# A change to a kernel

A Trainium2 kernel in raw Bass. Each change is traced through the code before it is run; then its result is given, and at the end why.

## The inputs

From the reference program:

~~~python
kernel_name = 'mk_recurrent_d2_jaxref_r8_695a0a'
~~~

The reference program's inputs, by name, type and shape:

~~~text
L0_attn_x: float32 [8, 512, 128]
L0_attn_Wq: float32 [128, 128]
L0_attn_Wk: float32 [128, 128]
L0_attn_Wv: float32 [128, 128]
L0_attn_Wo: float32 [128, 128]
L0_attn_bo: float32 [128]
L0_attn_gamma: float32 [128]
L0_attn_beta: float32 [128]
L0_ffn_router_w: float32 [8, 128]
L0_ffn_w1: float32 [8, 512, 128]
L0_ffn_b1: float32 [8, 512]
L0_ffn_w2: float32 [8, 128, 512]
L0_ffn_b2: float32 [8, 128]
L1_attn_Wqkv: float32 [384, 128]
L1_attn_bqkv: float32 [384]
L1_attn_Wd: float32 [128, 128]
L1_attn_bd: float32 [128]
L1_ffn_w_g: float32 [128, 8]
L1_ffn_c_fc: float32 [8, 128, 512]
L1_ffn_c_proj: float32 [8, 512, 128]
~~~

## The kernel

This version passes the check below. Parts that the changes do not touch are left out, as marked.

~~~python
from contextlib import ExitStack
from itertools import count
import concourse.bass as bass
import numpy as np
from concourse import mybir
P = 128
B, L, D = 8, 512, 128
T = B * L
NT = T // P
LT = L // P
E, H = 8, 512
HC = H // P
NH = 16
HD = D // NH
BH = B * NH
CAP = 1280
SUB = 32
NSUB = P // SUB
TURN = 16
TILES = (2, 2, 3, 3)
NSLOT = NH // 2
K_PARTS = (0, 1, 2, 0, 1, 0)
Q_PARTS = (0, 0, 0, 1, 1, 2)
ROWS = len(K_PARTS) * HD
PAD = P // 2 - ROWS
EPS = 1e-5
BIG = -2.0 ** 100
F32 = mybir.dt.float32
BF16 = mybir.dt.bfloat16
F32R = mybir.dt.float32r
U32 = mybir.dt.uint32
I32 = mybir.dt.int32
ALU = mybir.AluOpType
ACT = mybir.ActivationFunctionType
AX_X = mybir.AxisListType.X
TS = 256
NTL = (2 * T + E * (TS - 1)) // TS
ROW = 132
STEPS = T // TS
SPARE = 13
SENDS = 40
N_SET = -(-E * CAP // P // SPARE) + -(-2 * NT // SPARE)
STAGES = count()
class Chain:
    def __init__(self, eng, sem):
        self.eng, self.sem, self.n = eng, sem, 0
    def __call__(self, ins):
        self.n += 1
        ins.then_inc(self.sem, 1)
        self.eng.wait_ge(self.sem, self.n)
def tensors(nc, ctx):
    sems, stage = [], next(STAGES)
    def sb(name, shape, dt=F32):
        return ctx.enter_context(nc.sbuf_tensor(name, shape, dt))
    def sem(name):
        sems.append(nc.alloc_semaphore(f"{name}_{stage}"))
        return sems[-1]
    def clear():
        if sems:
            nc.clear_and_free_semaphores(sems)
            nc.all_engine_barrier()
    ctx.callback(clear)
    return sb, sem
def normalise(nc, name, x_dram, x, xn, xnT, wg, ident, bank, loads=None, prepare=None):
    G = LT
    with ExitStack() as ctx:
        sb, sem = tensors(nc, ctx)
        stats = sb(name + "stats", [P, NT, 6])
        mv = sb(name + "mv", [P, NT, 2])
        rstd = sb(name + "rstd", [P, NT])
# ... lines 71 to 88 left out
        def _(dve):
            link = Chain(dve, dve_done)
            def statistics(g):
                s = slice(g * G, (g + 1) * G)
# ... lines 93 to 101 left out
            def scale(g):
                dve.wait_ge(std_ready, g + 1)
                s = slice(g * G, (g + 1) * G)
# ... lines 105 to 115 left out
        def _(pe):
# ... lines 117 to 120 left out
            for g in range(B):
# ... lines 122 to 124 left out
                for t in range(G):
                    last = nc.tensor.transpose(bank[g % 2][:, t * P:(t + 1) * P], xn[:, g * G + t, :], ident[:, :])
# ... lines 127 to 131 left out
        def _(act):
# ... lines 133 to 136 left out
            for g in range(B):
# ... lines 138 to 140 left out
                nc.scalar.copy(xnT[:, g * L:(g + 1) * L], bank[g % 2][:, :]).then_inc(copied, 1)
def linear_attention(nc, xn, xnT, s, rows, mv, rstd, wk, wqv, wo, w_in, ident, bank, send, blank_second):
    with ExitStack() as ctx:
        sb, sem = tensors(nc, ctx)
# ... lines 145 to 166 left out
        def _(pe):
# ... lines 168 to 180 left out
            def turn_k(b):
# ... lines 182 to 184 left out
                for t in range(LT):
                    last = nc.tensor.transpose(ps_kT[:, t * P:(t + 1) * P], ek[:, t * P:(t + 1) * P], ident[:, :])
                last.then_inc(k_turned, 1)
            def turn_q(b):
# ... lines 189 to 191 left out
                for t in range(LT):
                    last = nc.tensor.transpose(ps_qT[:, t * P:(t + 1) * P], eq[:, t, :], ident[:, :])
# ... lines 194 to 222 left out
        def _(act):
            for b in range(B):
# ... lines 225 to 235 left out
                for i in range(2):
                    last = nc.scalar.copy(v[:, 2 * i:2 * i + 2, :],
# ... lines 238 to 250 left out
                nc.scalar.copy(eqT[:, :], ps_qT[:, :]).then_inc(q_copied, 1)
# ... lines 252 to 254 left out
        def _(dve):
            link = Chain(dve, dve_done)
            def row(i):
                return rows[:, i:i + 1, :].broadcast_to([P, LT, D])
# ... lines 259 to 268 left out
            def keys(b):
# ... lines 270 to 277 left out
            keys(0)
            for b in range(B):
# ... lines 280 to 292 left out
                if b + 1 < B:
                    keys(b + 1)
# ... lines 295 to 312 left out
def route(nc, name, capacity, rows, slot, wt, eid, const, bank, loads=None):
    with ExitStack() as ctx:
        sb, sem = tensors(nc, ctx)
# ... lines 316 to 324 left out
        tiles, last_tile, first = sb(name + "tiles", [P, E]), sb(name + "last_tile", [P, E]), sb(name + "first", [P, E])
# ... lines 326 to 331 left out
        steps, tile_no = const["steps"], const["tile_no"]
# ... lines 333 to 339 left out
        def _(pool):
            for k in range(2):
                nc.gpsimd.memset(rows[k][:, :, D + 1:ROW], 0.0)
                nc.gpsimd.iota(rows[k][:, :, D:D + 1].bitcast(I32).rearrange("p t a -> p (t a)"), [[P, NT]], base=k * T,
# ... lines 344 to 351 left out
        def _(act):
            act.wait_ge(gap_ready, 1)
            nc.scalar.activation(gap[:, :], gap[:, :], ACT.Exp).then_inc(gap_exp, 1)
            for h in range(2):
                ts = slice(h * NT // 2, (h + 1) * NT // 2)
                nc.scalar.copy(rows[1][:, ts, 0:D], rows[0][:, ts, 0:D])
        @block.vector
        def _(dve):
# ... lines 360 to 387 left out
            if capacity is None:
                link(nc.vector.tensor_tensor(more[:, :, :], steps[:, :].rearrange("p (a j) -> p a j", a=1).broadcast_to([P, E, STEPS]),
                                             place[:, 1, :, NT - 1:NT].broadcast_to([P, E, STEPS]), ALU.is_lt))
                link(nc.vector.tensor_reduce(tiles[:, :], more[:, :, :], AX_X, ALU.add))
                link(nc.vector.tensor_tensor_scan(last_tile[:, :], ones[:, 0:E], tiles[:, :], 0.0, ALU.mult, ALU.add))
                link(nc.vector.tensor_tensor(first[:, :], last_tile[:, :], tiles[:, :], ALU.subtract))
# ... lines 394 to 422 left out
def send_rows(nc, pool, rows, slot, rows_dram, rows_set, n_set, sent, which):
    pool.wait_ge(rows_set, 16 * n_set)
    for k, t in (divmod(n, NT) for n in which):
        nc.gpsimd.indirect_dma_start(rows_dram, bass.IndirectOffsetOnAxis(slot[:, k, t:t + 1], 0),
                                     rows[k][:, t, :], None).then_inc(sent, 16)
    if which.stop == 2 * NT:
        pool.wait_ge(sent, 16 * 2 * NT)
def routed_experts(nc, name, eid, rows_dram, o_dram, w1_dram, w2_dram, b1_dram, b2_dram, ident, bank, big, finish):
    NB, NO = 6, 4
    s, lrows, mv, rstd = finish
    with ExitStack() as ctx:
        sb, sem = tensors(nc, ctx)
# ... lines 435 to 466 left out
        def _(pe):
            def turn(i):
# ... lines 469 to 471 left out
                for j in range(2):
                    last = nc.tensor.transpose(bank[i % 2][:, j * P:(j + 1) * P], xt[i % NB][:, j, 0:D], ident[:, :])
                last.then_inc(turned, 1)
            def up(i):
# ... lines 476 to 479 left out
                for hc in range(HC):
                    nc.tensor.matmul(big[1 + i % 2][:, hc * TS:(hc + 1) * TS], w1[i % NB][:, hc * P:(hc + 1) * P], xT[i % 2][:, :],
# ... lines 482 to 500 left out
        def _(act):
            for i in range(NTL):
# ... lines 503 to 505 left out
                for hc in range(HC):
                    act.wait_ge(up_mm, HC * i + 2 * (hc // 2) + 2)
                    nc.scalar.activation(h[i % 2][:, hc, :], big[1 + i % 2][:, hc * TS:(hc + 1) * TS], ACT.Gelu,
# ... lines 509 to 552 left out
def combine_rows(nc, name, x, s, wt, o_dram, out_dram, stored, wait):
    with ExitStack() as ctx:
        sb, sem = tensors(nc, ctx)
# ... lines 556 to 558 left out
        scaled, summed, silu_done, prod_done, done = (sem(name + "scaled"), sem(name + "summed"), sem(name + "silu"),
                                                      sem(name + "prod"), sem(name + "done"))
        block = ctx.enter_context(nc.Block())
        @block.sync
        def _(sp):
# ... lines 564 to 567 left out
            for b in range(B):
                sp.wait_ge(done, b + 1)
# ... lines 570 to 574 left out
        def _(dve):
# ... lines 576 to 581 left out
            def close(b):
                ts = slice(b * LT, (b + 1) * LT)
# ... lines 584 to 586 left out
                nc.vector.tensor_tensor(x[:, ts, :], g[:, b % 2, :, :], x[:, ts, :], ALU.add).then_inc(done, 1)
# ... lines 588 to 593 left out
        def _(act):
# ... lines 595 to 600 left out
            for b in range(B):
# ... lines 602 to 604 left out
                if b >= 2:
                    act.wait_ge(done, b - 1)
                nc.scalar.activation(g[:, b % 2, :, :], r[1][:, b * LT:(b + 1) * LT, :], ACT.Silu).then_inc(silu_done, 1)
class ExpertSteps:
# ... lines 609 to 611 left out
    def __init__(self, nc, sb, sem, rows_dram, o_dram, w1_dram, w2_dram, ident, turn_bank, up_banks, down_bank):
        self.nc, self.ident = nc, ident
# ... lines 614 to 638 left out
    def turn(self, pe, k):
# ... lines 640 to 642 left out
        for j in range(2):
            last = self.nc.tensor.transpose(self.turn_bank[:, j * P:(j + 1) * P], self.xt[k % self.NX][:, j, 0:D], self.ident[:, :])
# ... lines 645 to 666 left out
    def keep_turned(self, act, k):
# ... lines 668 to 670 left out
        self.nc.scalar.copy(self.xT[:, :], self.turn_bank[:, 0:TS]).then_inc(self.xT_done, 1)
# ... lines 672 to 678 left out
    def keep_out(self, act, k):
# ... lines 680 to 682 left out
        self.nc.scalar.copy(self.o[k % self.NO][:, :, :].rearrange("p j d -> p (j d)"), self.down_bank[:, 0:2 * D]).then_inc(self.o_done, 1)
# ... lines 684 to 697 left out
def project_qkv(nc, xnT, wT, wsT, bias, rot, w_in, bank, k_stack, q_stack, vT_dram, send):
    with ExitStack() as ctx:
        sb, sem = tensors(nc, ctx)
# ... lines 701 to 715 left out
        def _(sp):
            def stack_parts(b0, b1):
                for i, (stack, parts) in enumerate(((q_stack, Q_PARTS), (k_stack, K_PARTS))):
                    sp.wait_ge(split_done, 2 * (b1 - 1) + i + 1)
                    for term, p in enumerate(parts):
                        for hh in range(2):
                            sp.dma_start(stack[b0:b1, hh, term * HD:(term + 1) * HD].rearrange("b d s t -> (d s) b t"),
                                         split[64 * hh:64 * hh + 64, i, b0:b1, p, :]).then_inc(stacked, 16)
            for n in range(B // 2):
# ... lines 725 to 728 left out
                sp.dma_start(vT_dram[:, 2 * n * L:(2 * n + 2) * L], v[:, n % 2, :, :].rearrange("p b t -> p (b t)")).then_inc(v_out[n % 2], 16)
# ... lines 730 to 748 left out
        def _(act):
            act.wait_ge(w_in, 64)
            for b in range(B):
                n = b // 2
                for i in range(2):
                    act.wait_ge(rotated, 2 * b + i + 1)
                    nc.scalar.copy(split[:, i, b, 0, :], qk[:, i, b % 2, :]).then_inc(hi_done, 1)
# ... lines 756 to 759 left out
                for i in range(2):
                    act.wait_ge(rest_done, 2 * b + i + 1)
                    nc.scalar.copy(split[:, i, b, 1, :], rest[:, i, b % 2, :]).then_inc(mid_done, 1)
# ... lines 763 to 781 left out
            for b in range(B):
                rotate(b, 0)
                rotate(b, 1)
                if b:
                    lowest(b - 1)
                for i in range(2):
                    dve.wait_ge(hi_done, 2 * b + i + 1)
                    nc.vector.tensor_tensor(rest[:, i, b % 2, :], qk[:, i, b % 2, :], split[:, i, b, 0, :],
                                            ALU.subtract).then_inc(rest_done, 1)
            lowest(B - 1)
def solve_attention(nc, A, Apos, Ed, rows_dram, o_dram, send_rest, w, k_stack, q_stack, vT_dram, max_dram):
    bank, big, ident = w["bank"], w["big"], w["ident"]
    with ExitStack() as ctx:
        sb, sem = tensors(nc, ctx)
        probs = sb("Kst_Pn", [P, NSLOT * L])
        assert SUB * P == NSLOT * L
        Kst = [probs[:, i * NSLOT * L // 2:(i + 1) * NSLOT * L // 2].bitcast(BF16).rearrange("p (s t) -> p s t", s=NSLOT)
               for i in range(2)]
        Pn = probs[:, :].rearrange("p (q k) -> p q k", k=SUB)
        Qmax = [sb(f"Qmax{i}", [P, NH, P], BF16) for i in range(2)]
        Qexp = [sb(f"Qexp{i}", [P, NH, P], BF16) for i in range(2)]
        Eoff = sb("Eoff", [P, 4, 3, 2, P])
        RT = sb("RT", [P, NSUB, SUB, SUB])
        rZ = sb("rZ", [P, P])
        before = sb("before", [P, SUB, SUB])
        prod = sb("prod", [P, HD, SUB])
        later, term = sb("later", [P, HD, SUB]), sb("later_term", [P, HD, SUB])
        mx = sb("mx", [P, 2, BH])
        mxp = sb("mxp", [P, 3, BH], BF16)
        mxT = sb("mxT", [P, 3, P], BF16)
        masks = sb("masks", [P, 2, P], BF16)
        identb = sb("identb", [P, P], BF16)
        one = sb("one", [P, 32])
        c_in = sem("solve_c_in")
        steps = ExpertSteps(nc, sb, sem, rows_dram, o_dram, w["L1_ffn_c_fc"], w["L1_ffn_c_proj"], ident, bank[2], bank[3:5], bank[5])
        with nc.Block() as block:
            @block.sync
            def _(sp):
                sp.dma_start(RT[:, 0, 0:8, :].rearrange("p (a t) q -> p a (t q)", a=2), w["masks"]).then_inc(c_in, 16)
                for i in range(2):
                    steps.load_expert(sp, i)
            @block.vector
            def _(dve):
                nc.vector.tensor_copy(identb[:, :], ident[:, :])
                nc.vector.memset(Qmax[1][:, :, :], 0.0)
                dve.wait_ge(c_in, 16)
                nc.vector.tensor_copy(masks[:, :, :], RT[:, 0, 0:8, :].rearrange("p (a t) q -> p a (t q)", a=2))
            @block.gpsimd
            def _(pool):
                nc.gpsimd.memset(Qmax[0][:, :, :], 0.0)
        for I in range(-1, LT):
            attend(nc, I, A, vT_dram, ident, Kst, Qmax, Qexp, k_stack, q_stack, max_dram, mx, mxp, mxT,
                   masks, identb, Ed, Eoff, Apos, one, RT, bank, big, send_rest)
            if I >= 0:
                solve_block(nc, I, Ed, RT, before, rZ, Pn, prod, later, term, A, Apos, ident, bank, big[3], steps)
def attend(nc, I, A, vT_dram, ident, Kst, Qmax, Qexp, k_stack, q_stack, max_dram, mx, mxp, mxT, masks,
           identb, Ed, Eoff, Apos, one, RT, bank, big, send_rest):
    now, ahead = I >= 0, I + 1 < LT
    scale = float(HD) ** -0.5
    n_loads = 2 * (2 * now + ahead)
    keys_now, keys_ahead = (I + 1) * P, (I + 2) * P
    keys = keys_ahead if ahead else keys_now
    with ExitStack() as ctx:
        sb, sem = tensors(nc, ctx)
        keys_in = [[sem(f"keys_in{i}_{half}") for half in range(2)] for i in range(2)]
        queries_in = [sem(f"queries_in{i}") for i in range(2)]
        max_mm, max_done, exp_mm, exp_done = sem("max_mm"), sem("max_done"), sem("exp_mm"), sem("exp_done")
        sum_mm, sum_read, v_in = sem("sum_mm"), sem("sum_read"), sem("v_in")
        parts_done, max_turned, max_copied, max_out = sem("parts"), sem("max_turned"), sem("max_copied"), sem("max_out")
        one_cleared = sem("one_cleared")
        block = ctx.enter_context(nc.Block())
        per_bank = L // keys_ahead if ahead else 1
        max_banks = (bank[4], bank[5], bank[7])
        n_max = NH // per_bank
        n_big = 2 if ahead else 3
        if I < 0:
            @block.gpsimd
            def _(pool):
                for i in range(2):
                    nc.gpsimd.memset(Qexp[i][:, :, :], 0.0)
                nc.gpsimd.memset(Apos[:, :], 1.0)
                nc.gpsimd.memset(one[:, :], 0.0).then_inc(one_cleared, 1)
                pool.wait_ge(one_cleared, 1)
                nc.gpsimd.memset(one[:, HD:HD + 1], 1.0)
                send_rest(pool)
        @block.sync
        def _(sp):
            def free(b, pairs):
                if b >= 0 and now:
                    sp.wait_ge(exp_mm, NSLOT * b + pairs)
                if b >= 0 and ahead:
                    sp.wait_ge(max_mm, n_max * b + n_max * pairs // NSLOT)
            def load_keys(b, half):
                slots = slice(half * NSLOT // 2, (half + 1) * NSLOT // 2)
                sp.dma_start(Kst[b % 2][:, slots, 0:keys],
                             k_stack[b, :, :, slots, 0:keys].rearrange("h r s t -> (h r) s t")).then_inc(keys_in[b % 2][half], 16)
            def load_queries(b):
                for hh in range(2):
                    r = slice(64 * hh, 64 * hh + ROWS)
                    if now:
                        sp.dma_start(Qexp[b % 2][r, hh::2, :], q_stack[b, hh, :, :, I * P:keys_now]).then_inc(queries_in[b % 2], 16)
                        sp.dma_start(Qexp[b % 2][64 * hh + ROWS:64 * hh + ROWS + 3, hh::2, :],
                                     max_dram[b, hh].rearrange("s p q -> p s q")).then_inc(queries_in[b % 2], 16)
                    if ahead:
                        sp.dma_start(Qmax[b % 2][r, hh::2, :],
                                     q_stack[b, hh, :, :, keys_now:keys_ahead]).then_inc(queries_in[b % 2], 16)
            for b in range(B):
                free(b - 2, NSLOT // 2)
                load_keys(b, 0)
                free(b - 2, NSLOT)
                load_queries(b)
                load_keys(b, 1)
            if now:
                heads = vT_dram.rearrange("(u g d) (b t) -> g b u d t", g=4, d=HD, b=B)
                for g in range(4):
                    for b in range(B):
                        sp.dma_start(A[SUB * g + LT * b:SUB * g + LT * (b + 1), :, I * P:keys_now],
                                     heads[g, b, :, :, I * P:keys_now]).then_inc(v_in, 16)
                sp.wait_ge(v_in, 16 * 4 * B)
            if ahead:
                sp.wait_ge(max_copied, 1)
                sp.dma_start(max_dram.rearrange("b h s p q -> (b h s) p q"), mxT[:, :, :]).then_inc(max_out, 16)
                sp.wait_ge(max_out, 16)
        @block.tensor
        def _(pe):
            def exp_logits(b, s):
                n = b * NSLOT + s
                if n >= n_big:
                    pe.wait_ge(exp_done, n - n_big + 1)
                for J in range(I + 1):
                    out = big[n % n_big][:, J * 2 * P:(J + 1) * 2 * P]
                    last = nc.tensor.matmul(out, Kst[b % 2][:, s, J * P:(J + 1) * P], Qexp[b % 2][:, 2 * s:2 * s + 2, :],
                                            start=True, stop=(J < I), skip_group_check=True)
                last = nc.tensor.matmul(out, identb[:, :], masks[:, 1:2, :].broadcast_to([P, 2, P]), start=False,
                                        stop=True, skip_group_check=True)
                last.then_inc(exp_mm, 1)
            def max_logits(b, n):
                m = b * n_max + n
                out = max_banks[m % 3]
                if m >= 3:
                    pe.wait_ge(max_done, m - 2)
                diagonal = out[:, 0:per_bank * keys_ahead].rearrange("p (h t) -> p h t", h=per_bank)[:, :, keys_now:keys_ahead]
                nc.tensor.matmul(diagonal, identb[:, :], masks[:, 0:1, :].broadcast_to([P, per_bank, P]), start=True,
                                 stop=False, skip_group_check=True)
                for j in range(per_bank):
                    h = n * per_bank + j
                    last = nc.tensor.matmul(out[:, j * keys_ahead:(j + 1) * keys_ahead], Qmax[b % 2][:, h, :],
                                            Kst[b % 2][:, h // 2, 0:keys_ahead], start=False, stop=(j == per_bank - 1),
                                            skip_group_check=True)
                last.then_inc(max_mm, 1)
            def sums(b, u):
                n = b * NSLOT + 2 * u
                pe.wait_ge(exp_done, n + 2)
                if u == 0 and b >= 1:
                    pe.wait_ge(sum_read, b)
                for J in range(I, -1, -1):
                    for g in range(4):
                        bh = b * NH + 4 * u + g
                        row = (J * BH + bh) * (HD + 1)
                        last = nc.tensor.matmul(bank[6][32 * g:32 * g + 32, u * P:(u + 1) * P],
                                                one[:, :] if J == I else Apos[:, row:row + 32],
                                                Ed[:, SUB * g + LT * b + u, :] if J == I else Eoff[:, (n + g // 2) % 4, J, g % 2, :],
                                                start=(J == I), stop=(J == 0), skip_group_check=True)
                last.then_inc(sum_mm, 1)
            for b in range(B):
                for s in range(NSLOT):
                    if s == 0:
                        pe.wait_ge(queries_in[b % 2], 16 * n_loads * (b // 2 + 1))
                    if s % (NSLOT // 2) == 0:
                        pe.wait_ge(keys_in[b % 2][2 * s // NSLOT], 16 * (b // 2 + 1))
                    if now:
                        exp_logits(b, s)
                    for n in range(n_max * s // NSLOT, n_max * (s + 1) // NSLOT if ahead else 0):
                        max_logits(b, n)
                    if now and s % 2 == n_big - 2 and (b or s > 1):
                        sums(*divmod(b * LT + s // 2 - 1, LT))
            if now:
                sums(B - 1, LT - 1)
                turn_probs(nc, Ed, ident, bank[0], 0)
            if ahead:
                pe.wait_ge(parts_done, 5)
                for i in range(3):
                    last = nc.tensor.transpose(bank[4][:, :].bitcast(BF16)[:, i * P:(i + 1) * P], mxp[:, i, :], identb[:, :])
                last.then_inc(max_turned, 1)
        @block.scalar
        def _(act):
            for n in range(B * NSLOT if now else 0):
                b, s = divmod(n, NSLOT)
                act.wait_ge(exp_mm, n + 1)
                if I:
                    if n >= 4:
                        act.wait_ge(sum_mm, n // 2 - 1)
                    nc.scalar.activation(Eoff[:, n % 4, 0:I, :, :].rearrange("p j h q -> p (j h q)"),
                                         big[n % n_big][:, 0:I * 2 * P], ACT.Exp, scale=scale)
                nc.scalar.activation(Ed[:, :, :].rearrange("p (g t) q -> p g t q", g=4)[:, 2 * (n % 2):2 * (n % 2) + 2, n // 2, :],
                                     big[n % n_big][:, I * 2 * P:(I + 1) * 2 * P].rearrange("p (j q) -> p j q", j=2),
                                     ACT.Exp, scale=scale).then_inc(exp_done, 1)
        @block.vector
        def _(dve):
            for b in range(B):
                if ahead:
                    cols = mx[:, 0, b * NH:(b + 1) * NH].rearrange("p (j s) -> p s j", j=2)
                    for n in range(n_max):
                        m = b * n_max + n
                        dve.wait_ge(max_mm, m + 1)
                        h = n * per_bank
                        out = cols[:, h // 2, h % 2:h % 2 + 1] if per_bank == 1 else cols[:, h // 2:(h + per_bank) // 2, :]
                        logits = max_banks[m % 3][:, 0:per_bank * keys_ahead]
                        if per_bank > 1:
                            logits = logits.rearrange("p (s j t) -> p s j t", j=2, t=keys_ahead)
                        nc.vector.tensor_reduce(out, logits, AX_X, ALU.max, negate=True).then_inc(max_done, 1)
                if now:
                    dve.wait_ge(sum_mm, LT * (b + 1))
                    nc.vector.tensor_copy(RT[:, :, LT * b:LT * (b + 1), :].rearrange("p c u q -> p u c q"),
                                          bank[6][:, :].rearrange("p (u c q) -> p u c q", u=LT, c=NSUB)).then_inc(sum_read, 1)
            if ahead:
                link = Chain(dve, parts_done)
                dve.wait_ge(max_done, B * n_max)
                link(nc.vector.tensor_copy(mxp[:, 0, :], mx[:, 0, :]))
                link(nc.vector.tensor_tensor(mx[:, 1, :], mx[:, 0, :], mxp[:, 0, :], ALU.subtract))
                link(nc.vector.tensor_copy(mxp[:, 1, :], mx[:, 1, :]))
                link(nc.vector.tensor_tensor(mx[:, 0, :], mx[:, 1, :], mxp[:, 1, :], ALU.subtract))
                link(nc.vector.tensor_copy(mxp[:, 2, :], mx[:, 0, :]))
                dve.wait_ge(max_turned, 1)
                nc.vector.tensor_copy(mxT[:, :, :].rearrange("p a q -> p (a q)"),
                                      bank[4][:, :].bitcast(BF16)[:, 0:3 * P]).then_inc(max_copied, 1)
def turn_probs(nc, Ed, ident, out, g):
    ks = slice(g * TURN // SUB * SUB, (g * TURN // SUB + 1) * SUB)
    for i in range(TURN):
        last = nc.tensor.transpose(out[:, i * SUB:(i + 1) * SUB], Ed[ks, :, g * TURN + i], ident[ks, ks])
    return last
def solve_block(nc, I, Ed, RT, before, rZ, Pn, prod, later, term, A, Apos, ident, bank, wide, steps):
    k0 = I * steps.N // LT
    tiles = [range(k0 + sum(TILES[:c]), k0 + sum(TILES[:c + 1])) for c in range(NSUB)]
    per_sub = SUB // TURN
    ops = 4 * (SUB - 1)
    half = 4 * P
    with ExitStack() as ctx:
        sb, sem = tensors(nc, ctx)
        own_done, base_done = sem("own_done"), sem("base_done")
        probs_turned, probs_in = sem("probs_turned"), sem("probs_in")
        row_done, rows_turned, act_kept, dve_kept = sem("row_done"), sem("rows_turned"), sem("act_kept"), sem("dve_kept")
        later_mm = sem("later_mm")
        block = ctx.enter_context(nc.Block())
        t0 = I * P
        rows = Apos[:, I * BH * (HD + 1):(I + 1) * BH * (HD + 1)].rearrange("p (t g d) -> p d g t", g=4, d=HD + 1)
        @block.sync
        def _(sp):
            for k in range(tiles[0].start, tiles[-1].stop):
                if k % steps.PER_EXPERT == 0 and k >= 2 * steps.PER_EXPERT:
                    steps.load_expert(sp, k // steps.PER_EXPERT)
                steps.load_rows(sp, k)
        @block.tensor
        def _(pe):
            def turn_next(c):
                for g in range(per_sub * c, per_sub * (c + 1)):
                    if g >= 2:
                        pe.wait_ge(probs_in, g - 1)
                    turn_probs(nc, Ed, ident, bank[g % 2], g).then_inc(probs_turned, 1)
            def turn_rows(c):
                pe.wait_ge(row_done, ops * (c + 1))
                for d in range(HD):
                    last = nc.tensor.transpose(wide[0:(c + 1) * SUB, d * P:(d + 1) * P], A[:, d, t0:t0 + (c + 1) * SUB], ident[:, :])
                    if d % 4 == 3:
                        last.then_inc(rows_turned, 1)
            def later_sums(c):
                pe.wait_ge(act_kept, c)
                pe.wait_ge(dve_kept, c)
                for t in range(SUB):
                    for g in range(4):
                        row = (I * BH + 4 * t + g) * (HD + 1)
                        last = nc.tensor.matmul(wide[SUB * g:SUB * (g + 1), t * HD:(t + 1) * HD],
                                                Ed[0:c * SUB, SUB * g + t, c * SUB:(c + 1) * SUB], Apos[0:c * SUB, row:row + HD],
                                                start=True, stop=True, skip_group_check=True)
                last.then_inc(later_mm, 1)
            turn_probs(nc, Ed, ident, bank[1], 1).then_inc(probs_turned, 1)
            for c in range(NSUB):
                if c + 1 < NSUB:
                    turn_next(c + 1)
                for k in tiles[c]:
                    if k == tiles[0].start:
                        steps.turn(pe, k)
                    steps.up(pe, k)
                    if k + 1 < tiles[-1].stop:
                        steps.turn(pe, k + 1)
                    steps.down(pe, k)
                turn_rows(c)
                if c + 1 < NSUB:
                    later_sums(c + 1)
        @block.scalar
        def _(act):
            for c in range(NSUB):
                for k in tiles[c]:
                    if k == tiles[0].start:
                        steps.keep_turned(act, k)
                    steps.gelu(act, k)
                    if k + 1 < tiles[-1].stop:
                        steps.keep_turned(act, k + 1)
                    steps.keep_out(act, k)
                ks = slice(c * SUB, (c + 1) * SUB)
                act.wait_ge(rows_turned, 2 * c + 1)
                nc.scalar.copy(rows[ks, 0:4, :, :], wide[ks, 0:half].rearrange("p (d g t) -> p d g t", d=4, g=4)).then_inc(act_kept, 1)
        @block.gpsimd
        def _(pool):
            for c in range(NSUB):
                ts = slice(t0 + c * SUB, t0 + (c + 1) * SUB)
                first = c * SUB * SUB
                diag = Pn.rearrange("p q k -> p (q k)")[:, first:first + (SUB - 1) * (SUB + 1) + 1:SUB + 1]
                pool.wait_ge(probs_in, per_sub * (c + 1))
                nc.gpsimd.tensor_tensor(A[:, :, ts], A[:, :, ts], diag.rearrange("p (a i) -> p a i", a=1).broadcast_to([P, HD, SUB]),
                                        ALU.mult).then_inc(own_done, 1)
                pool.wait_ge(own_done, 2 * c + 1)
                nc.gpsimd.memset(diag, 1.0).then_inc(own_done, 1)
                for k in tiles[c]:
                    steps.send(pool, k)
            if I == LT - 1:
                steps.wait_sent(pool)
        @block.vector
        def _(dve):
            base = Chain(dve, base_done)
            def add_term(c, sums):
                qs = slice(c * SUB, (c + 1) * SUB)
                ts = slice(t0 + c * SUB, t0 + (c + 1) * SUB)
                base(nc.vector.tensor_tensor(term[:, :, :], sums,
                                             rZ[:, qs].rearrange("p (a q) -> p a q", a=1).broadcast_to([P, HD, SUB]), ALU.mult))
                dve.wait_ge(own_done, 2 * c + 1)
                base(nc.vector.tensor_tensor(A[:, :, ts], A[:, :, ts], term[:, :, :], ALU.add))
            def turn_before(c):
                base(nc.vector.transpose(before[:, :, :], RT[:, c, :, :].rearrange("p t q -> p q t")))
                base(nc.vector.reciprocal(rZ[:, c * SUB:(c + 1) * SUB], before[:, :, HD]))
            def scale_probs(c):
                for g in range(per_sub * c, per_sub * (c + 1)):
                    gs = slice(g * TURN, (g + 1) * TURN)
                    if g:
                        dve.wait_ge(probs_turned, g)
                    nc.vector.tensor_tensor(Pn[:, gs, :], bank[g % 2][:, 0:TURN * SUB].rearrange("p (q k) -> p q k", k=SUB),
                                            rZ[:, gs].rearrange("p (q a) -> p q a", a=1).broadcast_to([P, TURN, SUB]),
                                            ALU.mult).then_inc(probs_in, 1)
            def add_before(c):
                add_term(c, before[:, :, 0:HD].rearrange("p q d -> p d q"))
                if c + 1 < NSUB:
                    turn_before(c + 1)
            def keep_rows(c):
                ks = slice(c * SUB, (c + 1) * SUB)
                dve.wait_ge(rows_turned, 2 * c + 2)
                nc.vector.tensor_copy(rows[ks, 4:8, :, :], wide[ks, half:2 * half].rearrange("p (d g t) -> p d g t", d=4, g=4)).then_inc(dve_kept, 1)
            def add_later(c):
                dve.wait_ge(later_mm, c)
                base(nc.vector.transpose(later[:, :, :], wide[:, 0:SUB * HD].rearrange("p (t d) -> p d t", d=HD)))
                add_term(c, later[:, :, :])
            turn_before(0)
            for c in range(NSUB):
                scale_probs(c)
                if c:
                    keep_rows(c - 1)
                add_before(c)
                if c:
                    add_later(c)
                dve.wait_ge(own_done, 2 * c + 2)
                k0 = t0 + c * SUB
                for r in range(1, SUB):
                    n = ops * c + 4 * (r - 1)
                    for i in range(2):
                        if r > 1:
                            dve.wait_ge(row_done, n - 1 + i)
                        ds = slice(i * HD // 2, (i + 1) * HD // 2)
                        nc.vector.tensor_tensor(prod[:, ds, 0:r + 1], A[:, ds, k0:k0 + r + 1],
                                                Pn[:, c * SUB + r:c * SUB + r + 1, 0:r + 1].broadcast_to([P, HD // 2, r + 1]),
                                                ALU.mult).then_inc(row_done, 1)
                    for i in range(2):
                        dve.wait_ge(row_done, n + 1 + i)
                        ds = slice(i * HD // 2, (i + 1) * HD // 2)
                        nc.vector.tensor_reduce(A[:, ds, k0 + r], prod[:, ds, 0:r + 1], AX_X, ALU.add).then_inc(row_done, 1)
            keep_rows(NSUB - 1)
def project_and_combine(nc, x, x_dram, s, w, Apos, wt, o_dram, out_dram, stored):
    bank, ident = w["bank"], w["ident"]
    with ExitStack() as ctx:
        sb, sem = tensors(nc, ctx)
        wdT, bd, aT = sb("wdT", [P, D]), sb("bd", [P, D]), sb("aT", [P, T])
        rows = sb("rows_b", [P, 2, LT, P])
        r = [sb(f"last_r{k}", [P, NT, D]) for k in range(2)]
        g = sb("last_g", [P, 2, LT, D])
        w_in, picked = sem("wd_in"), sem("picked")
        in_sems = [sem(f"last_in{b}") for b in range(B)]
        turned, copied, mm, read = sem("a_turned"), sem("a_copied"), sem("wd_mm"), sem("wd_read")
        scaled, summed, silu_done, prod_done, done = (sem("last_scaled"), sem("last_summed"), sem("last_silu"),
                                                      sem("last_prod"), sem("last_done"))
        block = ctx.enter_context(nc.Block())
        @block.sync
        def _(sp):
            sp.dma_start(wdT[:, :], w["wdT"]).then_inc(w_in, 16)
            sp.dma_start(bd[:, :], w["bd"].rearrange("(a d) -> a d", a=1).broadcast_to([P, D])).then_inc(w_in, 16)
            for b in range(B):
                ts = slice(b * LT, (b + 1) * LT)
                for k in range(2):
                    sp.dma_start(r[k][:, ts, :],
                                 o_dram[k * T + b * L:k * T + (b + 1) * L].rearrange("(t p) d -> p t d", p=P)).then_inc(in_sems[b], 16)
                sp.dma_start(x[:, ts, :], x_dram[b].rearrange("(t p) d -> p t d", p=P)).then_inc(in_sems[b], 16)
            for b in range(B):
                sp.wait_ge(done, b + 1)
# ... lines 1182 to 1185 left out
        def _(pool):
            for b in range(B):
# ... lines 1188 to 1191 left out
                nc.gpsimd.tensor_copy(rows[:, b % 2, :, :].rearrange("p i (h d) -> p i h d", h=NH),
                                      Apos[:, 0:LT * BH * (HD + 1)].rearrange("p (i b h d) -> p b i h d", i=LT, b=B, h=NH)[:, b, :, :, 0:HD]
                                      ).then_inc(picked, 1)
        @block.tensor
        def _(pe):
# ... lines 1197 to 1205 left out
            for b in range(B):
# ... lines 1207 to 1209 left out
                for i in range(LT):
                    last = nc.tensor.transpose(bank[2 + b % 2][:, i * P:(i + 1) * P], rows[:, b % 2, i, :], ident[:, :])
# ... lines 1212 to 1216 left out
        def _(act):
            def gate_value(b):
                act.wait_ge(summed, b + 1)
                if b >= 2:
                    act.wait_ge(done, b - 1)
                nc.scalar.activation(g[:, b % 2, :, :], r[1][:, b * LT:(b + 1) * LT, :], ACT.Silu).then_inc(silu_done, 1)
            for b in range(B):
                act.wait_ge(turned, b + 1)
                nc.scalar.copy(aT[:, b * L:(b + 1) * L], bank[2 + b % 2][:, :]).then_inc(copied, 1)
# ... lines 1226 to 1233 left out
        def _(dve):
            def close(b):
                ts = slice(b * LT, (b + 1) * LT)
# ... lines 1237 to 1240 left out
                nc.vector.tensor_tensor(x[:, ts, :], g[:, b % 2, :, :], x[:, ts, :], ALU.add).then_inc(done, 1)
# ... lines 1242 to 1255 left out
def program(nc, w, cst, out):
    with ExitStack() as ctx:
        sb, sem = tensors(nc, ctx)
        big = [ctx.enter_context(nc.psum_tensor(f"banks{i}", [P, 1024], F32)) for i in range(4)]
        bank = [big[i // 2][:, (i % 2) * 512:(i % 2 + 1) * 512] for i in range(8)]
        rows_dram = nc.dram_tensor("rows_dram", (NTL * TS, ROW), F32).ap()
        o_dram = nc.dram_tensor("o_dram", (2 * T + SPARE * P, D), F32).ap()
        const = {n: sb(n + "_c", list(cst[n].shape)) for n in ("ident", "upper", "ones", "iota8")}
        made = {"spare": sb("spare_c", [P, 1]), "steps": sb("steps_c", [P, STEPS]), "tile_no": sb("tile_no_c", [P, NTL])}
        wg = [sb(f"wg{i}", [P, E]) for i in range(2)]
        c_in = sem("const_in")
        with nc.Block() as block:
# ... lines 1268 to 1275 left out
            def _(pool):
                nc.gpsimd.iota(made["steps"][:, :], [[TS, STEPS]], base=0, channel_multiplier=0, allow_small_or_imprecise_dtypes=True)
                nc.gpsimd.iota(made["spare"][:, :], [[0, 1]], base=E * CAP, channel_multiplier=1, allow_small_or_imprecise_dtypes=True)
                nc.gpsimd.iota(made["tile_no"][:, :], [[1, NTL]], base=0, channel_multiplier=0, allow_small_or_imprecise_dtypes=True)
        ident = const["ident"]
# ... lines 1281 to 1284 left out
        Ed = sb("Ed", [P, BH * P])
        xr1 = [Ed[:, k * NT * ROW:(k + 1) * NT * ROW].rearrange("p (t c) -> p t c", c=ROW) for k in range(2)]
        xnT1 = Ed[:, 2 * NT * ROW:2 * NT * ROW + T]
        x_dram = nc.dram_tensor("x_dram", (B, L, D), F32).ap()
        vT_dram = nc.dram_tensor("vT_dram", (P, T), F32).ap()
        k_stack = nc.dram_tensor("k_stack", (B, 2, ROWS + PAD, NSLOT, L), BF16).ap()
        q_stack = nc.dram_tensor("q_stack", (B, 2, ROWS, NSLOT, L), BF16).ap()
        max_dram = nc.dram_tensor("max_dram", (B, 2, NSLOT, 3, P), BF16).ap()
        more = {**w, **cst, "bank": bank, "big": big, "ident": ident}
        with ExitStack() as second:
            with ExitStack() as layer:
# ... lines 1296 to 1300 left out
                pad = sb("pad", [PAD, NSLOT * L], BF16)
# ... lines 1302 to 1304 left out
                rows, mv, rstd = sb("rows", [P, 3, D]), sb("ymv", [P, NT, 2]), sb("yrstd", [P, NT])
                with ExitStack() as part:
# ... lines 1307 to 1310 left out
                    def attention_weights(sp):
                        for dst, n in ((wk[:, :], "Wk"), (wqv[:, 0, :], "Wq"), (wqv[:, 1, :], "Wv"), (wo[:, :], "Wo")):
                            sp.dma_start(dst, w["L0_attn_" + n]).then_inc(w_in, 16)
                        for i, n in enumerate(("bo", "gamma", "beta")):
                            sp.dma_start(rows[:, i, :],
# ... lines 1316 to 1320 left out
                    def blank_second(sp):
                        sp.wait_ge(pad_set, 1)
                        for b in range(B):
                            sp.dma_start(k_stack[b, :, ROWS:].rearrange("h r s t -> r h (s t)"),
                                         pad[:, :].rearrange("p (a q) -> p a q", a=1).broadcast_to([PAD, 2, NSLOT * L])).then_inc(pad_out, 16)
# ... lines 1326 to 1339 left out
                    normalise(nc, "n0_", w["L0_attn_x"], x, xn, xnT, wg[0], ident, bank, attention_weights, blank_rows)
                    route(nc, "g0_", None, xr, slot, wt, eid, {**const, **made}, bank)
                    linear_attention(nc, xn, xnT, s, rows, mv, rstd, wk, wqv, wo, w_in, ident, bank,
                                     lambda pool: send_rows(nc, pool, xr, slot, rows_dram, rows_set, 6, sent, range(2 * NT)), blank_second)
                routed_experts(nc, "e0_", eid, rows_dram, o_dram, w["L0_w1T"], w["L0_w2T"], w["L0_b1T"], w["L0_ffn_b2"],
                               ident, bank, big, (s, rows, mv, rstd))
# ... lines 1346 to 1350 left out
                normalise(nc, "n1_", None, x, xr1[0][:, :, 0:D], xnT1, wg[1], ident, bank, wait_stored)
            with ExitStack() as part:
# ... lines 1353 to 1362 left out
                project_qkv(nc, xnT1, wT, wsT, bias, rot, w_in, bank, k_stack, q_stack, vT_dram,
                            lambda pool: send_rows(nc, pool, xr1, slot1, rows1_dram, rows1_set, N_SET, sent1, range(SENDS)))
        Apos = ctx.enter_context(nc.sbuf_tensor("Apos", [P, (LT * BH) * (HD + 1) + 32], F32))
        with ExitStack() as layer:
            sb, _ = tensors(nc, layer)
            A = sb("A", [P, HD, L])
            solve_attention(nc, A, Apos, Ed[:, :].rearrange("p (l q) -> p l q", q=P), rows1_dram, o1_dram,
                            lambda pool: send_rows(nc, pool, xr1, slot1, rows1_dram, rows1_set, N_SET, sent1, range(SENDS, 2 * NT)), more, k_stack, q_stack, vT_dram, max_dram)
        with ExitStack() as layer:
# ... lines 1372 to 1374 left out
            project_and_combine(nc, x, x_dram, s, more, Apos, wt1, o1_dram, out, out_stored)
def _layouts(a):
# ... lines 1377 to 1384 left out
    order = np.arange(D).reshape(NSLOT, 2, HD).transpose(1, 2, 0)
    swap = order[:, [1, 0, *range(2, HD)]].ravel()
# ... lines 1387 to 1395 left out
def _constants():
    i = np.arange(P)
    t = np.arange(L, dtype=np.float32)
    rot = np.zeros((2, HD, NSLOT, 2, L), np.float32)
    rot[:, :, :, 0], rot[:, :2, :, 0] = 1.0, np.cos(t)
    rot[:, 0, :, 1], rot[:, 1, :, 1] = -np.sin(t), np.sin(t)
    later = np.where(i[None, :] > i[:, None], BIG, 0.0)
    return {
        "rot": rot.reshape(P, 2, L),
        "masks": np.stack([later, later.T], axis=1).astype(np.float32),
        "ident": np.eye(P, dtype=np.float32),
# ... lines 1407 to 1429 left out
~~~

## The check

Each version is built for the chip and then run in the instruction-level simulator with its race detector on. The run must end, and the outputs must be finite and agree with the reference within bounds. A version can fail by a data race, a semaphore race, a deadlock, NaN or inf, wrong values, a read of memory that it has not written, or a refusal by the build. The simulator fills memory that was never written with NaN and refuses most reads of bytes that still belong to an earlier tile.

## Change 1, to the kernel above

~~~diff
--- before.py
+++ after.py
@@ -17,6 +17,7 @@
 SUB = 32
 NSUB = P // SUB
 TURN = 16
+FIRST = 5
 TILES = (2, 2, 3, 3)
 NSLOT = NH // 2
 K_PARTS = (0, 1, 2, 0, 1, 0)
@@ -1015,7 +1016,6 @@
     tiles = [range(k0 + sum(TILES[:c]), k0 + sum(TILES[:c + 1])) for c in range(NSUB)]
     per_sub = SUB // TURN
     ops = 4 * (SUB - 1)
-    half = 4 * P
     with ExitStack() as ctx:
         sb, sem = tensors(nc, ctx)
         own_done, base_done = sem("own_done"), sem("base_done")
@@ -1042,7 +1042,7 @@
                 pe.wait_ge(row_done, ops * (c + 1))
                 for d in range(HD):
                     last = nc.tensor.transpose(wide[0:(c + 1) * SUB, d * P:(d + 1) * P], A[:, d, t0:t0 + (c + 1) * SUB], ident[:, :])
-                    if d % 4 == 3:
+                    if d in (FIRST - 1, HD - 1):
                         last.then_inc(rows_turned, 1)
             def later_sums(c):
                 pe.wait_ge(act_kept, c)
@@ -1080,7 +1080,7 @@
                     steps.keep_out(act, k)
                 ks = slice(c * SUB, (c + 1) * SUB)
                 act.wait_ge(rows_turned, 2 * c + 1)
-                nc.scalar.copy(rows[ks, 0:4, :, :], wide[ks, 0:half].rearrange("p (d g t) -> p d g t", d=4, g=4)).then_inc(act_kept, 1)
+                nc.scalar.copy(rows[ks, 0:FIRST, :, :], wide[ks, 0:FIRST * P].rearrange("p (d g t) -> p d g t", d=FIRST, g=4)).then_inc(act_kept, 1)
         @block.gpsimd
         def _(pool):
             for c in range(NSUB):
@@ -1124,7 +1124,7 @@
             def keep_rows(c):
                 ks = slice(c * SUB, (c + 1) * SUB)
                 dve.wait_ge(rows_turned, 2 * c + 2)
-                nc.vector.tensor_copy(rows[ks, 4:8, :, :], wide[ks, half:2 * half].rearrange("p (d g t) -> p d g t", d=4, g=4)).then_inc(dve_kept, 1)
+                nc.vector.tensor_copy(rows[ks, FIRST:HD, :, :], wide[ks, FIRST * P:HD * P].rearrange("p (d g t) -> p d g t", g=4, t=SUB)).then_inc(dve_kept, 1)
             def add_later(c):
                 dve.wait_ge(later_mm, c)
                 base(nc.vector.transpose(later[:, :, :], wide[:, 0:SUB * HD].rearrange("p (t d) -> p d t", d=HD)))
~~~

### Trace

1. Hunks in order.
   - A constant `FIRST = 5` is added.
   - `half = 4 * P` is removed from `solve_block`.
   - In `turn_rows`, the `rows_turned` increments move from d = 3 and 7 to d = 4 and 7.
   - The scalar copy now covers `rows[ks, 0:5]` from `wide[ks, 0:640]`.
   - `keep_rows` now covers `rows[ks, 5:8]` from `wide[ks, 640:1024]`.
   - Semaphores involved: `rows_turned`, `act_kept`, `dve_kept`. PSUM: `wide`, which is `big[3]`.

2. Removed name. The printed body of `solve_block` uses `half` only in the two replaced copies. `half` in `attend` is a separate loop variable and parameter. No dangling reference remains in the printed lines.

3. Semaphore counts. HD = 128 // 16 = 8, so `d in (FIRST - 1, HD - 1)` is d in (4, 7), two increments per c. Totals are 2 after c = 0, 4 after c = 1 and 8 after c = 3. ACT waits for 2c+1 (1, 3, 5, 7) and DVE for 2c+2 (2, 4, 6, 8). Every count is reached, all from the same engine in order, so neither a hang nor an ambiguous wait arises.

4. Shapes. ACT: 640 = 5·4·32, so t = 32, matching `rows[ks, 0:5, :, :]` as [32, 5, 4, 32]. DVE: 384 columns with g = 4 and t = SUB = 32 give d = 3, matching 5:8. Together they cover d = 0..7 once, and d = 8, the column of ones, stays untouched. Values land where `later_sums` expects them. Both operands are fp32 PSUM reads into SBUF, which ACT and DVE may do.

5. Data coverage. ACT's columns 0:640 are the outputs of d = 0..4, and its increment rides on the d = 4 transpose. Matmuls complete in program order, so all five are written when the wait passes. At byte level nothing is read early.

6. Bank layout of `wide`. `big` tensors are [P, 1024] fp32, 4 KiB per partition, so each holds two 2 KiB banks. `bank = [big[i // 2][:, (i % 2) * 512:...` makes `wide` columns 0:512 bank 6 and 512:1024 bank 7. Transpose d writes `wide[0:(c + 1) * SUB, d * P:(d + 1) * P]`: d = 0..3 fall in bank 6 and d = 4..7 in bank 7. The old split at column 512 lay exactly on the boundary. The new one at 640 lies 128 columns inside bank 7.

7. Does anything keep ACT out of bank 7 while PE still writes it? First trip, c = 0: PE finishes d = 4, `rows_turned` becomes 1, and PE goes straight on to d = 5, 6, 7 at columns 640:1024, partitions 0:32, with no wait between them. ACT passes `act.wait_ge(rows_turned, 1)` and reads `wide[0:32, 0:640]`, whose last 128 columns are in bank 7, quadrant 0. Middle trip, c = 2: PE writes partitions 0:96 and ACT reads 64:96, sharing quadrant 2. Last, c = 3: PE writes 0:128 and ACT reads 96:128, sharing quadrant 3. Nothing orders ACT's read against d = 5..7. The Trainium skill's PSUM page says two engines on one bank and quadrant at once raise a collision even at disjoint columns, so disjoint addresses do not close this.

8. ACT against DVE. `keep_rows(c)` waits only for `rows_turned` 2c+2, not for `act_kept`. It reads `wide[ks, 640:1024]`, bank 7, the same quadrant as ACT's columns 512:640. The same page counts read against read as a collision. This is a second unordered pair, met after step 7's pair.

9. Later overwrites. `later_sums(c+1)` waits for `act_kept` and `dve_kept` to reach c+1 before writing `wide`, columns 0:256, and before reading `Apos`. The next `turn_rows` comes behind those waits in PE order. After c = 3 the block ends. These remain ordered.

10. Care for bank granularity elsewhere: in `routed_experts`, `act.wait_ge(up_mm, HC * i + 2 * (hc // 2) + 2)` holds ACT until both 256-column halves of a bank are written. That fits bank-level ordering being needed, and the changed split breaks it here.

11. Weighing. Indices, counts, shapes and values are sound. The fault is the missing order between the ACT copy and PE's d = 5..7 in bank 7, first met in the I = 0, c = 0 trip. The ACT/DVE pair follows. The numbers could still come out right if only byte overlap were examined, but the check names PSUM bank conflicts. The forecast is a data race of the bank-conflict kind.

Verdict before the run: it fails with a data race (chance of passing: 7 in 100).

### Result

The version failed with a data race.

~~~text
PsumBankConflict: PSUM bank conflict (core 0): Activation READ(banks3) and the earlier PE WRITE(banks3) both use PSUM bank 7, partitions 0-31, and nothing orders them: the earlier instruction is PE instruction #1610 and engine Activation is only synchronized with PE instructions through #1607.
Prior Instruction I-7652 :  PE Matmult out=[dt.float32@banks3_set+896:[[1024, 32], [1, 128]]] in=[dt.float32@ident_c_set:[[128, 128], [1, 128]], dt.float32@A_set+3584:[[4096, 128], [1, 32]]] start_tensor_calc=True stop_tensor_calc=True is_transpose=True tile_size=(128, 32) tile_position=(0, 0)  update:S[rows_turned_16]++1
Current Instruction I-8334 : ACT TensorCopy wait:S[rows_turned_16]>=1 out=[dt.float32@Apos_set:[[4640, 32], [1, 5], [9, 4], [36, 32]]] in=[dt.float32@banks3_set:[[1024, 32], [1, 640]]]  update:S[act_kept_16]++1
~~~

## Trying a fix

Step 7 found it: offset 896 is d = 7, PE #1610, while ACT's `rows_turned` >= 1 reaches only #1607, d = 4; both use bank 7. Step 8's ACT/DVE pair also needs order. ACT must wait for d = 7, and DVE for ACT's copy.

~~~diff
--- before.py
+++ after.py
@@ -1080,5 +1080,5 @@
                     steps.keep_out(act, k)
                 ks = slice(c * SUB, (c + 1) * SUB)
-                act.wait_ge(rows_turned, 2 * c + 1)
+                act.wait_ge(rows_turned, 2 * c + 2)
                 nc.scalar.copy(rows[ks, 0:FIRST, :, :], wide[ks, 0:FIRST * P].rearrange("p (d g t) -> p d g t", d=FIRST, g=4)).then_inc(act_kept, 1)
         @block.gpsimd
@@ -1125,4 +1125,5 @@
                 ks = slice(c * SUB, (c + 1) * SUB)
                 dve.wait_ge(rows_turned, 2 * c + 2)
+                dve.wait_ge(act_kept, c + 1)
                 nc.vector.tensor_copy(rows[ks, FIRST:HD, :, :], wide[ks, FIRST * P:HD * P].rearrange("p (d g t) -> p d g t", g=4, t=SUB)).then_inc(dve_kept, 1)
             def add_later(c):
~~~

Count 2c+2 puts ACT's read behind all eight transposes, and `act_kept` >= c+1 puts DVE's bank 7 read behind ACT's copy. The 5/3 split stays. The new wait closes no cycle in the printed lines: ACT's copy c needs PE's `turn_rows(c)`, which never needs `keep_rows(c)`. Later increments follow the counted ones on the same engine. The remaining risk is an expert-step dependency in left-out lines. Chance of passing: 93 in 100.

The patched version passed the check.

The run confirms that the two waits together end the conflict; the patched version was not run on a chip. Neither wait was tested alone, so the need for the `act_kept` wait rests on the code. The patch cures the fault and keeps the 5/3 split. It gives up two overlaps: ACT's copy with d = 5..7, and ACT's copy with DVE's. No wait now uses the d = 4 increment by itself.

## Why change 1 failed

The deciding rule goes by bank and partitions, not by bytes; it is in the message and in the Trainium skill's PSUM page. Before the change, `half` put the split on the bank boundary: ACT read only bank 6 once d = 3 was done, and DVE read bank 7 only after d = 7.

A chip is exposed too when the accesses overlap in time: the PSUM page measures a TensorE write against a ScalarE read on one bank and quadrant as `PSUM_COLLISION`, status 1004, with mostly wrong data for the reader. This kernel was not run on a chip.

The trace in hindsight. Step 7 decided it, on the bank boundary found in step 6. The counts and shapes of steps 3 and 4 hold when recomputed.

One clause is false: step 11 says that the check names PSUM bank conflicts, but the check's text lists a data race and no bank conflict among its causes of failure; the run's message is what names the bank conflict. The forecast does not depend on it.

Step 8's ACT and DVE reads of bank 7 are unordered in the failing version, but the run stopped earlier, so that conflict was not shown. The patched version orders them through `act_kept`. Step 10 rests partly on left-out lines, since the `up_mm` increments are not printed.

To carry over. When a change moves the split of a PSUM tile between two reading engines, compare the new column with the 512-column fp32 bank boundary, and check that each read is ordered against every write or read that another engine makes in the same bank and quadrant, even at disjoint columns.
